# A change to a kernel

A Trainium2 kernel in Tile. Each change is traced through the code before it is run; then its result is given, and at the end why.

## The inputs

From the reference program:

~~~python
kernel_name = 'mk_adaln_d2_jaxref_r8_28c836'
~~~

The reference program's inputs, by name, type and shape:

~~~text
L0_attn_x: float32 [8, 256, 128]
L0_attn_w_qkv: float32 [384, 128]
L0_attn_w_gated: float32 [128, 128]
L0_attn_w_proj: float32 [128, 128]
L0_attn_gn_weight: float32 [128]
L0_attn_gn_bias: float32 [128]
L0_ffn_Wg: float32 [128, 8]
L0_ffn_W1: float32 [8, 128, 512]
L0_ffn_b1: float32 [8, 512]
L0_ffn_W2: float32 [8, 512, 128]
L0_ffn_b2: float32 [8, 128]
L0_c: float32 [8, 128]
L0_wmod: float32 [128, 768]
L1_attn_Wq: float32 [128, 128]
L1_attn_Wk: float32 [128, 128]
L1_attn_Wv: float32 [128, 128]
L1_attn_Wo: float32 [128, 128]
L1_ffn_router_w: float32 [8, 128]
L1_ffn_router_b: float32 [8]
L1_ffn_gate_w: float32 [8, 512, 128]
L1_ffn_up_w: float32 [8, 512, 128]
L1_ffn_down_w: float32 [8, 128, 512]
L1_c: float32 [8, 128]
L1_wmod: float32 [128, 768]
~~~

## The kernel

This version passes the check below. Parts that the changes do not touch are left out, as marked.

~~~python
from contextlib import ExitStack
import numpy as np
import concourse.bass as bass
import concourse.tile as tile
from concourse import mybir
from concourse.masks import make_causal_mask, make_identity
from concourse._compat import with_exitstack
FP = mybir.dt.float32
BF = mybir.dt.bfloat16
I32 = mybir.dt.int32
U32 = mybir.dt.uint32
AF = mybir.ActivationFunctionType
ALU = mybir.AluOpType
AX = mybir.AxisListType
P = 128
B, T, C = 8, 256, 128
NH, HD = 16, 8
NE, FF = 8, 512
NFC = FF // P
G = 4
GT = B * T // G
NTL = GT // P
HG = 2
HT = HG * NTL
NB = (2 * G * NTL * P + NE * (P - 1)) // P
EARLY = -(-(2 * HT * P - NE * (P - 1)) // P)
NS = (2 * HT * P + NE * (P - 1)) // P
LATE = NB - EARLY
CHUNKS = [(j, min(j + 3, EARLY)) for j in range(0, EARLY, 3)]
# ... lines 30 to 33 left out
AHEAD = 16
# ... lines 35 to 48 left out
def kernel_body(
# ... lines 50 to 60 left out
    l1_wr: bass.AP,
    l1_br: bass.AP,
    l1_ew: bass.AP,
    l1_c: bass.AP,
    l1_wmod: bass.AP,
    rope: bass.AP,
    headcols: bass.AP,
    headdiag: bass.AP,
    headpairs: bass.AP,
    out: bass.AP,
):
    nc = tc.nc
    const = ctx.enter_context(tc.tile_pool(name="const", bufs=1))
    ew = ctx.enter_context(tc.tile_pool(name="ew", bufs=6))
    wk = ctx.enter_context(tc.tile_pool(name="wk", bufs=2))
    sm = ctx.enter_context(tc.tile_pool(name="sm", bufs=3))
    ps = ctx.enter_context(tc.tile_pool(name="ps", bufs=2, space=bass.MemoryType.PSUM))
    def load(name, src, tag=None):
        t = const.tile(list(src.shape), FP, tag=tag or name, name=name)
# ... lines 80 to 82 left out
    x_view = x_in.rearrange("(g t p) c -> g p t c", p=P, t=NTL)
    out_view = out.rearrange("(g t p) c -> g p t c", p=P, t=NTL)
    xg.append(load("x0", x_view[0]))
    c0_sb = load("c0", l0_c)
    wmod0_sb = load("wmod0", l0_wmod, "wmod")
    w0_sb = load("w0", l0_w)
    rope_sb = load("rope", rope)
    for g in range(1, G):
        xg.append(load(f"x{g}", x_view[g]))
    cols_sb = load("cols", headcols)
    diag_sb = load("diag", headdiag)
    pairs_sb = load("pairs", headpairs)
    gn_sb = load("gn", l0_gn)
    wg_sb = load("wg", l0_wg)
    b2_sb = load("b2", l0_b2)
    c1_sb = load("c1", l1_c)
    wmod1_sb = load("wmod1", l1_wmod, "wmod")
    w1a_sb = load("w1a", l1_w)
    wr_sb = load("wr", l1_wr)
    br_sb = const.tile([P, NE], FP, tag="br", name="br_sb")
# ... lines 103 to 108 stand in the diff
    nc.vector.tensor_copy(ident16, ident)
    cmask = const.tile([P, P], BF, tag="cmask", name="cmask")
    make_causal_mask(nc, cmask, mask_val=-1e30)
    tri = const.tile([P, P], FP, tag="tri", name="tri")
    nc.gpsimd.memset(tri, 1.0)
    nc.gpsimd.affine_select(
        out=tri, in_=tri, compare_op=ALU.is_ge, fill=0.0, base=0,
        pattern=[[1, P]], channel_multiplier=-1,
    )
    mhalf = const.tile([P, NTL], FP, tag="mhalf", name="mhalf")
    nc.gpsimd.memset(mhalf, -0.5)
    iota = const.tile([P, NE], FP, tag="iota", name="iota")
    nc.gpsimd.iota(iota, pattern=[[1, NE]], base=0, channel_multiplier=0,
                   allow_small_or_imprecise_dtypes=True)
    before16 = const.tile([P, P], BF, tag="before16", name="before16")
    upto = const.tile([P, NE, NE], FP, tag="upto", name="upto")
    marks = const.tile([P, 2, NE, HT], FP, tag="marks", name="marks")
    row16 = const.tile([P, P], BF, tag="row16", name="row16")
    block = const.tile([P, NB], FP, tag="block", name="block")
    token_row = const.tile([P, 1], FP, tag="token_row", name="token_row")
# ... lines 129 to 134 stand in the diff
        vtiles.append(vzt)
        vz.append(vzt[:, : 4 * P].rearrange("p (j c) -> p j c", j=4))
        vd.append(
            vzt.rearrange("p (j x) -> p j x", x=P + HD)[:, :, :P]
            .rearrange("p j (i m) -> p j i m", i=4)[:, :, :, :HD]
        )
    ones16 = const.tile([P, P], BF, tag="ones16", name="ones16")
    zmax, tag_no = [], [0]
    for u in range(2):
        zmax.append(const.tile([P, 4, 4, 32], BF, tag=f"zmax{u}", name=f"zmax{u}"))
    def bank(tag, name):
        return ps.tile([P, 512], FP, tag=tag, name=name, bufs=NSC if tag == "sc" else 8 - NSC)
    sides = []
    def tick():
        for side in list(sides):
            if next(side, True):
                sides.remove(side)
    def hop(step):
        for _ in range(PACE.get(step, 1)):
            yield
    def ticks(step):
        for _ in range(PACE.get(step, 1)):
            tick()
    def settle():
        while sides:
            tick()
    def blanks():
# ... lines 162 to 166 left out
        nc.gpsimd.affine_select(
            out=before16, in_=before16, compare_op=ALU.is_gt, fill=0.0, base=0,
            pattern=[[1, P]], channel_multiplier=-1,
        )
        nc.gpsimd.memset(upto, 1.0)
        nc.gpsimd.affine_select(
            out=upto, in_=upto, compare_op=ALU.is_ge, fill=0.0, base=0,
            pattern=[[1, NE], [-1, NE]], channel_multiplier=0,
        )
        for half in range(2):
            nc.gpsimd.iota(marks[:, half], pattern=[[0, NE], [P, HT]], base=P - 1 + half,
                           channel_multiplier=0, allow_small_or_imprecise_dtypes=True)
        nc.gpsimd.iota(row16, pattern=[[1, P]], base=0, channel_multiplier=0,
                       allow_small_or_imprecise_dtypes=True)
        nc.gpsimd.iota(block, pattern=[[1, NB]], base=0, channel_multiplier=0,
                       allow_small_or_imprecise_dtypes=True)
# ... lines 183 to 191 stand in the diff
            nc.gpsimd.memset(z, 0.0)
    made = {}
    def modulation(layer, c_sb, wmod_sb):
        sc = const.tile([P, B], FP, tag=f"sc{layer}", name=f"sc{layer}")
        nc.scalar.activation(sc, c_sb, AF.Silu)
        yield from hop("mod.silu")
        pm = bank("sc", f"pmod{layer}")
        pmv = pm[:, : 4 * B].rearrange("p (s b) -> p s b", s=4)
        for s in range(4):
            nc.tensor.matmul(pmv[:, s, :], lhsT=wmod_sb[:, s, :], rhs=sc, start=True, stop=True)
        mod = const.tile([P, 4, B], FP, tag=f"mod{layer}", name=f"mod{layer}")
# ... lines 203 to 205 left out
        gates = const.tile([P, B, 2, P], FP, tag=f"gates{layer}", name=f"gates{layer}")
        rows = const.tile([P, B, 2, P], FP, tag="rows", name=f"rows{layer}")
        made[layer] = (mod, gates, rows)
        for b in range(0, B, 2):
            yield from hop("mod.next")
            if b % 4 == 0:
                scb = wk.tile([P, 4, P], FP, tag="hm", name=f"scb{layer}_{b}")
                nc.vector.tensor_copy(scb, sc[:, b : b + 4].unsqueeze(2).to_broadcast([P, 4, P]))
                yield from hop("mod.scb")
            pg = bank("sc", f"pg{layer}_{b}")
# ... lines 216 to 223 left out
            nc.scalar.activation(size, pg, AF.Abs, scale=2.0)
            nc.vector.scalar_tensor_tensor(
                gates[:, b : b + 2].rearrange("p b s c -> p (b s c)"),
                size, 0.5, sign, ALU.max, ALU.mult,
            )
            yield from hop("mod.rows")
            pr = bank("sc", f"pr{layer}_{b}")
# ... lines 231 to 236 left out
            nc.scalar.copy(rows[:, b : b + 2, 0, :], prv[:, :, 0, :])
            nc.scalar.activation(rows[:, b : b + 2, 1, :], prv[:, :, 1, :], AF.Identity, bias=1.0)
    def transposed(key, tiles):
        pt = bank("sc", f"pt_{key}")
        for t, src in enumerate(tiles):
            nc.tensor.transpose(pt[:, t * P : (t + 1) * P], src, ident)
        return pt
    def inv_std(key, var, n):
        ve = sm.tile([P, n], FP, tag=f"ve{n}", name=f"ve_{key}")
        nc.vector.tensor_scalar(ve, var, EPS, None, ALU.add)
        rstd = sm.tile([P, n], FP, tag=f"rstd{n}", name=f"rstd_{key}")
# ... lines 248 to 262 stand in the diff
                nc.vector.tensor_scalar(
                    xn[:, t, :], xg[g][:, t, :], mv[:, t, 0:1], rstd[:, t : t + 1],
                    ALU.subtract, ALU.mult,
# ... lines 266 to 277 stand in the diff
        for n in range(2):
            b = 2 * g + n
            nc.scalar.activation(
                hT[:, n * T : (n + 1) * T], pt[:, n * T : (n + 1) * T], AF.Identity,
# ... lines 282 to 288 stand in the diff
        return p
    def by_token(name, hT, w):
        p = bank("sc", name)
        pv = p.rearrange("p (t c) -> p t c", t=NTL)
        for t in range(NTL):
            nc.tensor.matmul(
                pv[:, t, :], lhsT=hT[:, t * P : (t + 1) * P], rhs=w, start=True, stop=True
            )
        return pv
    def add_gated(key, g, gates, which, y, tmp=None, add=nc.gpsimd):
        if tmp is None:
            tmp = wk.tile([P, NTL, P], FP, tag="t3", name=f"res_{key}", bufs=1)
        for n in range(2):
            gt = gates[:, 2 * g + n, which, :].unsqueeze(1).to_broadcast([P, 2, P])
            nc.vector.tensor_tensor(
                tmp[:, 2 * n : 2 * n + 2, :], y[:, 2 * n : 2 * n + 2, :], gt, ALU.mult
            )
        add.tensor_tensor(xg[g], xg[g], tmp, ALU.add)
    def masked(name, src):
        nc.gpsimd.affine_select(
            out=src, in_=src, compare_op=ALU.is_ge, fill=0.0, base=0,
            pattern=[[0, 4], [1, P]], channel_multiplier=-1,
        )
    def placed(name, tag, src):
        z = wk.tile([P, 4, T], FP, tag=tag, name=name)
        for j in range(4):
            col = cols_sb[:, 0, j : j + 1]
            if j % 2 == 0:
                nc.scalar.activation(z[:, j, :], src, AF.Copy, scale=col)
            else:
                nc.gpsimd.tensor_scalar(z[:, j, :], src, col, 1.0, ALU.mult, ALU.mult)
# ... lines 320 to 323 left out
    routed, halfway = {}, {}
    def route(layer, half, ready, wr, bias):
        key = f"r{layer}_{half}"
        sh = [P, HT, NE]
        both = sm.tile([P, HT + 1, NE], BF, tag="both", name=f"both_{key}", bufs=2)
        nc.gpsimd.memset(both[:, HT, :], 0.0)
        lg = sm.tile(sh, FP, tag="lg", name=f"lg_{key}", bufs=2)
        mx = sm.tile(sh, FP, tag="mx", name=f"mx_{key}", bufs=2)
        mi = sm.tile(sh, U32, tag="mi", name=f"mi_{key}", bufs=2)
        for u in range(HG):
            g = HG * half + u
            while g not in ready:
                yield
            tiles = slice(u * NTL, (u + 1) * NTL)
            got = []
            hm = wk.tile([P, NTL, P], FP, tag="hm", name=f"hm_{key}_{u}")
            yield from modulated_norm(f"{key}_{u}", g, layer, SB, CB, got, hm)
            (hT,) = got
            p = bank("sc", f"plg_{key}_{u}")
            pv = p[:, : NTL * NE].rearrange("p (t e) -> p t e", t=NTL)
            for t in range(NTL):
# ... lines 345 to 351 stand in the diff
            if bias is None:
                nc.vector.tensor_copy(lg[:, tiles, :], pv)
            else:
                nc.vector.tensor_tensor(
                    lg[:, tiles, :], pv, bias.unsqueeze(1).to_broadcast([P, NTL, NE]), ALU.add
                )
# ... lines 358 to 364 stand in the diff
        for k in range(2):
            nc.vector.tensor_tensor(
                pick[:, k], iota.unsqueeze(1).to_broadcast(sh),
                at[:, k, :].unsqueeze(2).to_broadcast(sh), ALU.is_equal,
            )
        nc.vector.tensor_tensor(both[:, :HT, :], pick[:, 0], pick[:, 1], ALU.add)
# ... lines 371 to 377 stand in the diff
        for t in range(HT):
            nc.tensor.matmul(
                pc[:, t + 1 :, :], lhsT=ones16,
# ... lines 381 to 391 stand in the diff
            base2 = sm.tile([P, NE], FP, tag="base2", name=f"base2_{key}", bufs=1)
            past = sm.tile([P, 3, NE], FP, tag="past", name=f"past_{key}", bufs=1)
            known = sm.tile([P, NS], FP, tag="known", name=f"known_{key}", bufs=1)
            halfway[layer] = (left, base2, past, known)
        else:
# ... lines 397 to 403 stand in the diff
            nc.vector.tensor_tensor(total, count, left, ALU.add)
            count = total
        nc.vector.tensor_tensor(
            big, count.unsqueeze(2).to_broadcast([P, NE, HT]), marks[:, half], ALU.is_gt
        )
        need = sm.tile([P, NE], FP, tag="need", name=f"need_{key}", bufs=2)
        nc.vector.tensor_reduce(need, big, AX.X, ALU.add)
        nc.vector.tensor_tensor(big, upto, need.unsqueeze(1).to_broadcast([P, NE, NE]), ALU.mult)
        ends = sm.tile([P, NE], FP, tag="ends", name=f"ends_{key}", bufs=2)
        nc.vector.tensor_reduce(ends, big, AX.X, ALU.add)
# ... lines 414 to 420 stand in the diff
            all_full = ends[:, NE - 1 : NE]
            nc.vector.tensor_tensor(step, iota, ends, ALU.subtract)
            nc.vector.tensor_scalar(step, step, all_full, float(P), ALU.add, ALU.mult)
            nc.vector.scalar_tensor_tensor(
                over, need.unsqueeze(1).to_broadcast(sh), float(P), pos[:, :HT, :],
                ALU.mult, ALU.is_le,
            )
            nc.vector.tensor_tensor(
                over, over, step.unsqueeze(1).to_broadcast(sh), ALU.mult
            )
            nc.vector.scalar_tensor_tensor(
                at_slot, first.unsqueeze(1).to_broadcast(sh), float(P), pos[:, :HT, :],
                ALU.mult, ALU.add,
            )
        else:
            nc.vector.tensor_tensor(step, first, iota, ALU.subtract)
            nc.vector.tensor_scalar(step, step, float(NE - 1), float(P), ALU.add, ALU.mult)
            nc.vector.tensor_tensor(
                over, pos[:, :HT, :], left.unsqueeze(1).to_broadcast(sh), ALU.add
            )
            nc.vector.scalar_tensor_tensor(
                over, over, float(P), step.unsqueeze(1).to_broadcast(sh), ALU.is_ge, ALU.mult
            )
            nc.vector.tensor_tensor(
                at_slot, pos[:, :HT, :], base2.unsqueeze(1).to_broadcast(sh), ALU.add
            )
        nc.vector.tensor_tensor(at_slot, at_slot, over, ALU.add)
        mine = wk.tile([P, 2, HT, NE], FP, tag="mine", name=f"mine_{key}", bufs=1)
        nc.vector.tensor_tensor(
            mine, pick, at_slot.unsqueeze(1).to_broadcast([P, 2, HT, NE]), ALU.mult
        )
        slot_f = sm.tile([P, 2, HT], FP, tag="slf", name=f"slf_{key}", bufs=2)
        nc.vector.tensor_reduce(slot_f, mine, AX.X, ALU.add)
        slot = sm.tile([P, 2, HT], I32, tag="slot", name=f"slot_{key}")
        nc.vector.tensor_copy(slot, slot_f)
        row = sm.tile([P, 2, HT], I32, tag="row", name=f"row_{key}", bufs=2)
        nc.vector.tensor_tensor(row, slot, low_bits, ALU.bitwise_and)
        part = sm.tile([P, 2, 2, HT], FP, tag="part", name=f"part_{key}")
# ... lines 459 to 465 stand in the diff
        if half == 0:
            nc.vector.tensor_scalar(behind[:, 0, :], ends, token_row[:, 0:1], None, ALU.is_le)
            nc.vector.tensor_reduce(ex_f, behind[:, 0, :], AX.X, ALU.add)
            nc.vector.tensor_copy(ex, ex_f)
        else:
            nc.vector.tensor_tensor(past[:, 2, :], past[:, 2, :], ends, ALU.add)
            nc.vector.tensor_scalar(behind, past, token_row[:, 0:1], None, ALU.is_le)
# ... lines 473 to 479 stand in the diff
        )[..., :n_blocks]
        nc.vector.tensor_tensor(
            owner[:, 1],
            block[:, lo : lo + n_blocks].unsqueeze(1).unsqueeze(1).to_broadcast(per),
            part[:, 0].unsqueeze(3).to_broadcast(per), ALU.is_equal,
        )
        nc.vector.tensor_scalar(owner[:, 0], owner[:, 1], token_row[:, 0:1], None, ALU.mult)
# ... lines 487 to 493 stand in the diff
                for k in range(2):
                    hot = sm.tile([P, P], BF, tag="hot", name=f"hot_{key}_{k}_{t}", bufs=4)
                    nc.vector.tensor_scalar(
                        hot, row16, part[:, 1, k, t : t + 1], None, ALU.is_equal
                    )
                    hots.append(hot)
            if t == 2:
                pown = bank("sc", f"pown_{key}")[:, : 2 * n_blocks].rearrange(
                    "p (i j) -> p i j", i=2
                )
            if t >= 2:
                for k in range(2):
                    nc.tensor.matmul(
                        pown, lhsT=hots[2 * (t - 2) + k], rhs=owner[:, :, k, t - 2, :],
# ... lines 508 to 522 stand in the diff
            nc.vector.tensor_copy(past[:, 0, :], ends)
            nc.vector.tensor_scalar(past[:, 1, :], iota, all_full, 1.0, ALU.add, ALU.add)
# ... lines 525 to 539 stand in the diff
        j = gathered.get(layer, 0)
        q = CHUNK_OF[j]
        t = j - CHUNKS[q][0]
        if t == 0:
            raw[layer, q] = wk.tile(
                [P, NTL, P], FP, tag="xr", name=f"xr_{layer}_{q}", bufs=AHEAD // NTL
            )
        half = int(j >= EARLY)
        token = routed[layer, half][4]
        col = j - half * EARLY
        gathered[layer] = j + 1
        nc.gpsimd.indirect_dma_start(
            out=raw[layer, q][:, t, :], out_offset=None,
            in_=xs[: HT * P, :] if half == 0 else xs[:, :],
# ... lines 554 to 564 stand in the diff
            a, b = CHUNKS[q]
            while gathered[layer] < b:
                if known_rows(layer, gathered[layer]):
                    gather(layer)
                else:
                    tick()
            n = b - a
            key = f"{layer}_{q}"
            xr = raw[layer, q]
            pt = transposed(f"s{key}", [xr[:, t, :] for t in range(n)])
            xT = wk.tile([P, NTL, P], FP, tag="t2", name=f"xT_{key}")
            nc.scalar.copy(xT[:, :n, :].rearrange("p t c -> p (t c)"), pt[:, : n * P])
            return xT
        full = []
        def matrices(j):
            ex = routed[layer, int(j >= EARLY)][3]
            src = blob[bass.ds(
                nc.sync.value_load(ex[j : j + 1, 0:1], min_val=0, max_val=NE - 1), 1
# ... lines 583 to 587 left out
            nc.sync.dma_start(out=we[:, : 2 * FF], in_=src[:, : 2 * FF])
            wd = wk.tile([P, FF], FP, tag="a", name=f"wd_{layer}_{j}", bufs=8)
            nc.sync.dma_start(out=wd, in_=src[:, 2 * FF :])
            return we, wd
        def leave(j, w2, h, yr):
            py = bank("sc", f"py_{layer}_{j}")[:, :P]
            for fc in range(NFC):
                nc.tensor.matmul(
                    py, lhsT=h[:, fc, :], rhs=w2[:, fc * C : (fc + 1) * C],
                    start=(fc == 0), stop=(fc == NFC - 1),
# ... lines 598 to 651 stand in the diff
            if at < HT:
                if t == 0:
                    accs.append(wk.tile([P, NTL, P], FP, tag="y0", name=f"acc_{key}_{u}"))
                yk = wk.tile([P, 2, P], FP, tag="yk", name=f"yk_{key}_{at}", bufs=4)
                yks[at] = yk
                for k in range(2):
                    nc.gpsimd.indirect_dma_start(
                        out=yk[:, k, :], out_offset=None,
                        in_=ys[: NS * P, :] if half == 0 else ys[:, :],
                        in_offset=bass.IndirectOffsetOnAxis(
                            ap=slot[:, k, at : at + 1], axis=0
# ... lines 663 to 672 stand in the diff
                            pw[:NE, j * P : (j + 1) * P], gw[:, 0, u * NTL + j, :], ident
                        )
                    gwT = wk.tile([P, GT], FP, tag="t3", name=f"gwT_{key}_{u}", bufs=1)[:NE, :]
                    nc.scalar.copy(gwT, pw[:NE, :])
                yk, acc = yks[at - 2], accs[u]
# ... lines 678 to 684 stand in the diff
                acc[:, t, :], yk[:, 1, :], w[:, 1, at - 2 : at - 1], acc[:, t, :],
                ALU.mult, ALU.add,
            )
# ... lines 688 to 700 stand in the diff
        t1 = wk.tile([P, 2, T], FP, tag="t1", name=f"{name}_1")
        t2 = wk.tile([P, 2, T], FP, tag="t2", name=f"{name}_2")
        for dst, wt, i in ((t1, w, tab), (t2, ws, tab + 1)):
            p = by_channel(f"p{name}{i}", wt, hT).rearrange("p (b t) -> p b t", b=2)
            nc.vector.tensor_tensor(
                dst, p, rope_sb[:, i, :].unsqueeze(1).to_broadcast([P, 2, T]), ALU.mult
            )
        r = wk.tile([P, GT], FP, tag=name[0] + "r", name=name)
        nc.gpsimd.tensor_tensor(r.rearrange("p (b t) -> p b t", b=2), t1, t2, ALU.add)
        return r
    def retention(groups, finished):
        grp, row = {}, {}
        rows = [(g, n) for g in groups for n in range(2)]
        def project(g):
# ... lines 715 to 717 left out
            (hT,) = got
            qr = rotated(f"q{key}", WQ, WQS, hT, 0)
            yield from hop("a0.q")
            kr = rotated(f"k{key}", WK, WKS, hT, 2)
            yield from hop("a0.k")
            v = wk.tile([P, NTL, P], FP, tag="v0", name=f"v_{key}")
            nc.scalar.copy(v, by_token(f"pv_{key}", hT, WV))
            y = wk.tile([P, 2, T], FP, tag="y0", name=f"y_{key}")
            S = wk.tile([P, 2, P], FP, tag="S", name=f"S_{key}")
            grp[g] = (hT, qr, kr, v, S, y)
            yield from hop("a0.v")
            pk = bank("sc", f"pk_{key}")
# ... lines 730 to 734 left out
            pS = bank("sc", f"pS_{key}")
# ... lines 736 to 744 left out
        def place(at):
# ... lines 746 to 749 left out
        def scores(at, c):
# ... lines 751 to 754 left out
            for i in range(4):
                part = slice(32 * i, 32 * i + 32)
                sc = bank("sc", f"rs_{g}_{n}_{c}_{i}").rearrange("p (j t) -> p j t", j=4)
                nc.tensor.matmul(
                    sc, lhsT=kr[part, t0 : t0 + P], rhs=z[part, :, c * P : (c + 1) * P],
# ... lines 760 to 773 left out
        def sums(at, c, as_):
# ... lines 775 to 783 left out
            for j in range(4):
                for i in range(4):
                    part = slice(32 * i, 32 * i + 32)
# ... lines 787 to 794 left out
        def normed(g, n):
            yield from hop("n.begin")
            key = f"a0_{g}"
            hT, y = grp[g][0], grp[g][5]
# ... lines 799 to 826 left out
            rstd = inv_std(f"gn{key}", pq[:, 0:2], 2)
# ... lines 828 to 845 left out
        for step, _ in enumerate(project(groups[0])):
# ... lines 847 to 849 left out
        for at, (g, n) in enumerate(rows):
# ... lines 851 to 868 left out
        for half in range(2):
# ... lines 870 to 884 left out
    class Attention:
# ... lines 886 to 933 left out
        def maxima(self, at, c, k):
            g, n = self.rows[at]
            row = self.row[at]
# ... lines 937 to 939 left out
            for i in range(4):
                sc = bank("sc", f"sm_{tag}_{i}").rearrange("p (j s) -> p j s", j=4)
                if k == c:
                    nc.tensor.matmul(
                        sc, lhsT=ident16, rhs=cmask.unsqueeze(1).to_broadcast([P, 4, P]),
# ... lines 945 to 948 left out
            for i in range(4):
                part = slice(32 * i, 32 * i + 32)
# ... lines 951 to 975 left out
                pt = ps.tile([P, 4, P], BF, tag="sc", name=f"pz_{g}_{n}_{c}", bufs=NSC)
# ... lines 977 to 984 left out
        def weights(self, at, c, k):
# ... lines 986 to 989 left out
            for i in range(4):
                part = slice(32 * i, 32 * i + 32)
                sc = bank("sc", f"se_{tag}_{i}").rearrange("p (j t) -> p j t", j=4)
# ... lines 993 to 995 left out
            for i in range(4):
                part = slice(32 * i, 32 * i + 32)
# ... lines 998 to 1008 left out
        def sums(self, at, c, k, es):
            g, n = self.rows[at]
            row = self.row[at]
# ... lines 1012 to 1067 left out
        def run(self):
            last = None
            rows = self.rows
            for at in range(len(rows)):
# ... lines 1072 to 1074 left out
                for r, (c, k) in enumerate(ROUNDS):
# ... lines 1076 to 1081 left out
                    ticks("att.maxima")
# ... lines 1083 to 1085 left out
                    if r == 0 and prep < len(rows):
                        self.place_k(prep)
                    if r == 1 and nxt < len(rows):
                        self.place_q(nxt)
                    ticks("att.sums")
            self.sums(*last)
    def hidden1(tag, we, xT):
        pg = bank("sc", f"pg_{tag}").rearrange("p (f t) -> p f t", f=NFC)
        pu = bank("sc", f"pu_{tag}").rearrange("p (f t) -> p f t", f=NFC)
        for i, p in enumerate((pg, pu)):
            for fc in range(NFC):
# ... lines 1097 to 1100 left out
        sg = wk.tile([P, NFC, P], FP, tag="t1", name=f"sg_{tag}")
        nc.scalar.activation(sg, pg, AF.Silu)
        h = wk.tile([P, NFC, P], FP, tag="hs", name=f"h_{tag}", bufs=3)
        nc.vector.tensor_tensor(h, pu, sg, ALU.mult)
        return h
    with tc.manual_schedule():
        sides.append(modulation(0, c0_sb, wmod0_sb))
        sides.append(blanks())
        kept, mixed, attended = set(), set(), set()
        def routing(half, *rest):
            yield from route(rest[0], half, *rest[1:])
            if half == 0:
                yield from begun(rest[0])
        for half in range(2):
            sides.append(routing(half, 0, kept, wg_sb, None))
        retention(range(G), kept.add)
        while 0 not in begin:
            tick()
        def later_modulation():
            while (0, 1) not in routed:
                yield
            yield from modulation(1, c1_sb, wmod1_sb)
# ... lines 1123 to 1133 stand in the diff
        while 1 not in begin:
# ... lines 1135 to 1142 stand in the diff
    p = np.arange(P)
    head, dim = p // HD, p % HD
    half = (dim // 2 * 2).astype(f)
    t = np.arange(T, dtype=f)
    inv_freq = (f(1.0) / f(10000.0) ** (half / f(HD))).astype(f)
    angle = (inv_freq[:, None] * t[None, :]).astype(np.float64)
    cos, sin = np.cos(angle), np.sin(angle)
    base = ((half + f(0.4) * f(HD)) / f(1.4 * HD)).astype(np.float64)
    power = (np.arange(T) - T // 2) / 512.0
    scale = base[:, None] ** power[None, :]
# ... lines 1153 to 1155 left out
    fq = scale * decay
    fk = HD**-0.5 / (scale * decay)
    rope = np.stack([cos * fq, sign * sin * fq, cos * fk, sign * sin * fk], axis=1).astype(f)
    place = (head[:, None] % 4 == np.arange(4)[None, :]).astype(np.float64)
    cols = np.stack([place, place * HD**-0.5], axis=1).astype(f)
    same = (head[:, None] == head[None, :]).astype(np.float64)
    diag = np.stack([same, same / HD], axis=1).astype(f)
    pairs = np.zeros((P, 2, 2, P))
    for c in range(P):
        at = 32 * (c // 32) + 16 * (c // HD % 2)
# ... lines 1166 to 1168 left out
def _laid_out(i):
    a = {k: np.asarray(v) for k, v in i.items()}
    pairs = np.arange(C) ^ 1
    wq, wk, wv = np.split(a["L0_attn_w_qkv"], 3, axis=0)
    l0_w = [wq.T, wq[pairs].T, wk.T, wk[pairs].T, wv.T, a["L0_attn_w_gated"].T, a["L0_attn_w_proj"].T]
    l1_w = [a[f"L1_attn_{n}"].T for n in ("Wq", "Wk", "Wv", "Wo")]
    def mods(w):
        return w.reshape(C, 6, C)[:, list(MOD_ORDER), :]
    return {
        "x_in": a["L0_attn_x"].reshape(B * T, C),
        "l0_w": np.stack(l0_w, axis=1),
        "l0_gn": np.stack([a["L0_attn_gn_weight"], a["L0_attn_gn_bias"]], axis=1),
        "l0_wg": a["L0_ffn_Wg"],
        "l0_ew": np.concatenate(
# ... lines 1183 to 1187 left out
            axis=2,
# ... lines 1189 to 1195 left out
        "l1_ew": np.concatenate(
# ... lines 1197 to 1201 left out
            axis=2,
# ... lines 1203 to 1207 left out
def kernel(**inputs):
# ... lines 1209 to 1212 left out
    for name, a in _laid_out(inputs).items():
        a = np.ascontiguousarray(a)
        arrays[f"in_{name}_dram"] = a
        args.append(
            nc.dram_tensor(
# ... lines 1218 to 1220 left out
    args.append(nc.dram_tensor("out_0_dram", (B * T, C), FP, kind="ExternalOutput").ap())
# ... lines 1222 to 1225 left out
~~~

## The check

Each version is built for the chip and then run in the instruction-level simulator with its race detector on. The run must end, and the outputs must be finite and agree with the reference within bounds. A version can fail by a data race, a semaphore race, a deadlock, NaN or inf, wrong values, a read of memory that it has not written, or a refusal by the build. The simulator fills memory that was never written with NaN and refuses most reads of bytes that still belong to an earlier tile. Tile gives a tile its slot at its first write; tiles of one tag take their slots in the order in which the code first writes them, while other ready work may be reordered; a deadlock over slots is found when the kernel is built. The race detector takes semaphore waits and drains, with what follows from them, as order. Queue order serves between TensorE's matmuls and transposes, except in the row-tile case below; on another engine it does not order a compute instruction's write after an earlier compute instruction's read, whatever the distance. It also counts as data races, when nothing orders them, two engines on one PSUM bank and 32-partition quadrant, reads included; two matmuls from different row tiles of one tiling mode into one bank and quadrant; and two Pool instructions in which different Q7 cores both read or both write the same 16 partitions, the cores being counted from each operand's start partition. A wait on an engine's compute instruction covers its earlier compute instructions. Most reads of SBUF or PSUM bytes last written under another tensor's name are refused, padding included.

## Change 1, to the kernel above

~~~diff
--- before.py
+++ after.py
@@ -103,6 +103,7 @@
     nc.sync.dma_start(out=br_sb, in_=l1_br.partition_broadcast(P))
     xs = tc.dram_tile([G * GT, C], FP, name="xs")
     ys = tc.dram_tile([NB * P, C], FP, name="ys")
+    yt = tc.dram_tile([NB * P + 2 * G * GT, C], FP, name="yt")
     ident = const.tile([P, P], FP, tag="ident", name="ident")
     make_identity(nc, ident)
     ident16 = const.tile([P, P], BF, tag="ident16", name="ident16")
@@ -129,6 +130,8 @@
     token_tile = const.tile([P, 2, 2, HT], FP, tag="token_tile", name="token_tile")
     low_bits = const.tile([P, 2, HT], I32, tag="low_bits", name="low_bits")
     seven = const.tile([P, 1], I32, tag="seven", name="seven")
+    slot_no = const.tile([P, NB], FP, tag="slot_no", name="slot_no")
+    token_bits = const.tile([P, LATE], I32, tag="token_bits", name="token_bits")
     vz, vd, vtiles = [], [], []
     for t in range(NTL):
         vzt = const.tile([P, 4 * (P + HD)], FP, tag=f"vz{t}", name=f"vz{t}")
@@ -183,9 +186,13 @@
         nc.gpsimd.iota(token_row, pattern=[[0, 1]], base=0, channel_multiplier=1,
                        allow_small_or_imprecise_dtypes=True)
         for half in range(2):
-            nc.gpsimd.iota(token_tile[:, half], pattern=[[0, 2], [1, HT]], base=half * HT,
-                           channel_multiplier=0, allow_small_or_imprecise_dtypes=True)
+            nc.gpsimd.iota(token_tile[:, half], pattern=[[2 * HT, 2], [1, HT]],
+                           base=NB + half * HT, channel_multiplier=0,
+                           allow_small_or_imprecise_dtypes=True)
         nc.gpsimd.iota(low_bits, pattern=[[0, 2], [0, HT]], base=P - 1, channel_multiplier=0)
+        nc.gpsimd.iota(slot_no, pattern=[[P, NB]], base=0, channel_multiplier=1,
+                       allow_small_or_imprecise_dtypes=True)
+        nc.gpsimd.iota(token_bits, pattern=[[0, LATE]], base=2 * HT * P - 1, channel_multiplier=0)
         nc.gpsimd.iota(seven, pattern=[[0, 1]], base=NE - 1, channel_multiplier=0)
         yield from hop("blanks")
         for z in zmax:
@@ -248,15 +255,16 @@
         nc.gpsimd.tensor_tensor(rstd, ve, mhalf[:, :n], ALU.pow)
         return rstd
     def modulated_norm(key, g, layer, shift, scale, got, hm=None):
+        part = key[: 4 if key[0] == "r" else 2]
         st = sm.tile([P, NTL, 6], FP, tag="lnst", name=f"lnst_{key}", bufs=2)
         mv = sm.tile([P, NTL, 2], FP, tag="lnmv", name=f"lnmv_{key}")
         for t in range(NTL):
             nc.vector.bn_stats(st[:, t, :], xg[g][:, t, :])
-        yield from hop(f"{key[:2]}.stats")
+        yield from hop(f"{part}.stats")
         for t in range(NTL):
             nc.vector.bn_aggr(mv[:, t, :], st[:, t, :])
         rstd = inv_std(key, mv[:, :, 1], NTL)
-        yield from hop(f"{key[:2]}.rstd")
+        yield from hop(f"{part}.rstd")
         xn = wk.tile([P, NTL, P], FP, tag="xn", name=f"xn_{key}")
         for n in range(2):
             for t in (2 * n, 2 * n + 1):
@@ -266,12 +274,12 @@
                 )
             if hm is not None:
                 b, rows = 2 * g + n, made[layer][2]
-                part = hm[:, 2 * n : 2 * n + 2, :]
+                rows_n = hm[:, 2 * n : 2 * n + 2, :]
                 sc, sh = (rows[:, b, i, :].unsqueeze(1).to_broadcast([P, 2, P]) for i in (1, 0))
-                nc.gpsimd.tensor_tensor(part, xn[:, 2 * n : 2 * n + 2, :], sc, ALU.mult)
-                nc.gpsimd.tensor_tensor(part, part, sh, ALU.add)
-            yield from hop(f"{key[:2]}.xn")
-        yield from hop(f"{key[:2]}.turn")
+                nc.gpsimd.tensor_tensor(rows_n, xn[:, 2 * n : 2 * n + 2, :], sc, ALU.mult)
+                nc.gpsimd.tensor_tensor(rows_n, rows_n, sh, ALU.add)
+            yield from hop(f"{part}.xn")
+        yield from hop(f"{part}.turn")
         pt = transposed(key, [xn[:, t, :] for t in range(NTL)])
         hT = wk.tile([P, GT], FP, tag="hT", name=f"hT_{key}", bufs=3)
         mod = made[layer][0]
@@ -282,7 +290,7 @@
                 bias=mod[:, shift, b : b + 1], scale=mod[:, scale, b : b + 1],
             )
         got.append(hT)
-        yield from hop(f"{key[:2]}.hT")
+        yield from hop(f"{part}.hT")
     def by_channel(name, w, hT):
         p = bank("sc", name)
         nc.tensor.matmul(p, lhsT=w, rhs=hT, start=True, stop=True)
@@ -345,7 +353,7 @@
                 nc.tensor.matmul(
                     pv[:, t, :], lhsT=hT[:, t * P : (t + 1) * P], rhs=wr, start=True, stop=True
                 )
-            yield from hop(f"r{layer}.logits")
+            yield from hop(f"{key}.logits")
             nc.scalar.dma_start(
                 out=xs.rearrange("(g t p) c -> g p t c", p=P, t=NTL)[g], in_=hm
             )
@@ -358,7 +366,7 @@
             for t in range(u * NTL, (u + 1) * NTL):
                 nc.vector.max(mx[:, t, :], lg[:, t, :])
                 nc.vector.max_index(mi[:, t, :], mx[:, t, :], lg[:, t, :])
-            yield from hop(f"r{layer}.top")
+            yield from hop(f"{key}.top")
         at = sm.tile([P, 2, HT], FP, tag="at", name=f"at_{key}", bufs=2)
         nc.vector.tensor_copy(at, mi[:, :, 0:2].rearrange("p t k -> p k t"))
         pick = wk.tile([P, 2, HT, NE], FP, tag="pick", name=f"pick_{key}")
@@ -371,7 +379,7 @@
         w = sm.tile([P, 4, HT], FP, tag="w2", name=f"w2_{key}")
         d, e = w[:, 2, :], w[:, 3, :]
         nc.vector.tensor_tensor(d, mx[:, :, 1], mx[:, :, 0], ALU.subtract)
-        yield from hop(f"r{layer}.both")
+        yield from hop(f"{key}.both")
         nc.scalar.activation(e, d, AF.Exp)
         pc = bank("sc", f"pc_{key}")[:, : (HT + 1) * NE].rearrange("p (t e) -> p t e", e=NE)
         nc.tensor.matmul(pc, lhsT=before16, rhs=both, start=True, stop=False, skip_group_check=True)
@@ -381,11 +389,11 @@
                 rhs=both[:, t, :].unsqueeze(1).to_broadcast([P, HT - t, NE]),
                 start=False, stop=(t == HT - 1), skip_group_check=True,
             )
-        yield from hop(f"r{layer}.count")
+        yield from hop(f"{key}.count")
         nc.vector.tensor_scalar(d, e, 1.0, None, ALU.add)
         nc.vector.reciprocal(w[:, 0, :], d)
         nc.vector.tensor_tensor(w[:, 1, :], e, w[:, 0, :], ALU.mult)
-        pos = sm.tile([P, HT + 1, NE], FP, tag="pos", name=f"pos_{key}", bufs=2)
+        pos = sm.tile([P, HT + 1, NE], FP, tag="pos", name=f"pos_{key}", bufs=1)
         nc.vector.tensor_copy(pos, pc)
         if half == 0:
             left = sm.tile([P, NE], FP, tag="left", name=f"left_{key}", bufs=1)
@@ -397,7 +405,7 @@
             while layer not in halfway:
                 yield
             left, base2, past, known = halfway[layer]
-        big = sm.tile([P, NE, NE], FP, tag="big", name=f"big_{key}", bufs=2)
+        big = sm.tile([P, NE, NE], FP, tag="big", name=f"big_{key}", bufs=1)
         count = pos[:, HT, :]
         if half == 1:
             total = sm.tile([P, NE], FP, tag="total", name=f"total_{key}", bufs=1)
@@ -414,7 +422,7 @@
         first = sm.tile([P, NE], FP, tag="first", name=f"first_{key}", bufs=2)
         nc.vector.tensor_tensor(first, ends, need, ALU.subtract)
         step = sm.tile([P, NE], FP, tag="step", name=f"step_{key}", bufs=2)
-        yield from hop(f"r{layer}.ends")
+        yield from hop(f"{key}.ends")
         at_slot = sm.tile(sh, FP, tag="lg", name=f"as_{key}", bufs=2)
         over = sm.tile(sh, FP, tag="over", name=f"over_{key}", bufs=1)
         if half == 0:
@@ -459,7 +467,7 @@
         nc.vector.tensor_copy(part[:, 1], row)
         nc.vector.tensor_tensor(part[:, 0], slot_f, part[:, 1], ALU.subtract)
         nc.vector.tensor_scalar(part[:, 0], part[:, 0], 1.0 / P, None, ALU.mult)
-        yield from hop(f"r{layer}.part")
+        yield from hop(f"{key}.part")
         ex = sm.tile([P, 1], I32, tag="ex", name=f"ex_{key}")
         ex_f = sm.tile([P, 1], FP, tag="exf", name=f"exf_{key}", bufs=1)
         behind = sm.tile([P, 3, NE], FP, tag="behind", name=f"behind_{key}", bufs=1)
@@ -473,7 +481,7 @@
             nc.vector.tensor_reduce(ex_f, behind, AX.XY, ALU.add)
             nc.vector.tensor_scalar(ex, ex_f, float(3 * NE - 1), None, ALU.min)
             nc.vector.tensor_tensor(ex, ex, seven, ALU.bitwise_and)
-        lo, n_blocks = ((0, NS), (EARLY, LATE))[half]
+        lo, n_blocks, fills = ((0, NS, EARLY), (EARLY, LATE, LATE))[half]
         per = [P, 2, HT, n_blocks]
         owner = wk.tile(
             [P, 2, 2, HT, LATE], BF, tag="owner", name=f"owner_{key}", bufs=1
@@ -487,7 +495,7 @@
         nc.vector.tensor_tensor(
             owner[:, 1], owner[:, 1], token_tile[:, half].unsqueeze(3).to_broadcast(per), ALU.mult
         )
-        yield from hop(f"r{layer}.owner")
+        yield from hop(f"{key}.owner")
         hots = []
         for t in range(HT + 2):
             if t < HT:
@@ -508,15 +516,32 @@
                         start=(t == 2 and k == 0), stop=(t == HT + 1 and k == 1),
                     )
             if t % 2 == 1:
-                yield from hop(f"r{layer}.hot")
-        token = sm.tile([P, LATE], I32, tag="token", name=f"token_{key}")
+                yield from hop(f"{key}.hot")
+        token = sm.tile([P, LATE], I32, tag="token", name=f"token_{key}", bufs=2)[:, :fills]
+        place = None
         low = sm.tile([P, LATE], FP, tag="low", name=f"low_{key}", bufs=1)[:, :n_blocks]
-        nc.vector.tensor_copy(low, pown[:, 0, :])
         if half == 0:
+            nc.vector.tensor_copy(low, pown[:, 0, :])
             nc.vector.scalar_tensor_tensor(
                 known, pown[:, 1, :], float(P), low, ALU.mult, ALU.add
             )
-            nc.vector.tensor_copy(token[:, :EARLY], known[:, :EARLY])
+        else:
+            n = NS - EARLY
+            nc.vector.tensor_tensor(low[:, :n], pown[:, 0, :n], known[:, EARLY:], ALU.add)
+            nc.vector.tensor_copy(low[:, n:], pown[:, 0, n:])
+            nc.vector.scalar_tensor_tensor(
+                low, pown[:, 1, :], float(P), low, ALU.mult, ALU.add
+            )
+        who = sm.tile([P, LATE], FP, tag="who", name=f"who_{key}", bufs=1)[:, :fills]
+        nc.vector.tensor_tensor(
+            who, (known, low)[half][:, :fills], slot_no[:, lo : lo + fills], ALU.max
+        )
+        if layer == 1:
+            place = sm.tile([P, LATE], I32, tag="place", name=f"place_{key}", bufs=2)[:, :fills]
+            nc.vector.tensor_copy(place, who)
+        nc.vector.tensor_scalar(token, who, float(-NB * P), None, ALU.add)
+        nc.vector.tensor_tensor(token, token, token_bits[:, :fills], ALU.bitwise_and)
+        if half == 0:
             nc.vector.scalar_tensor_tensor(left, need, -float(P), pos[:, HT, :], ALU.mult, ALU.add)
             nc.vector.tensor_scalar(base2, iota, all_full, float(P), ALU.add, ALU.mult)
             nc.vector.tensor_tensor(base2, base2, left, ALU.add)
@@ -525,15 +550,10 @@
             nc.vector.tensor_scalar(
                 past[:, 2, :], all_full.to_broadcast([P, NE]), float(NE), None, ALU.add
             )
-        else:
-            n = NS - EARLY
-            nc.vector.tensor_tensor(low[:, :n], low[:, :n], known[:, EARLY:], ALU.add)
-            nc.vector.scalar_tensor_tensor(
-                token, pown[:, 1, :], float(P), low, ALU.mult, ALU.add
-            )
-        yield from hop(f"r{layer}.token")
-        routed[layer, half] = (slot, w, pick, ex, token)
+        yield from hop(f"{key}.token")
+        routed[layer, half] = (slot, w, pick, ex, token, place)
     raw, begin, gathered = {}, set(), {}
+    written, read = [], []
     def known_rows(layer, j):
         return (layer, int(j >= EARLY)) in routed
     def gather(layer):
@@ -554,11 +574,12 @@
             in_offset=bass.IndirectOffsetOnAxis(ap=token[:, col : col + 1], axis=0),
         )
     def begun(layer):
-        for j in range(EARLY):
+        while gathered.get(layer, 0) < EARLY:
             gather(layer)
-            if j == CHUNKS[0][1] - 1:
+            if gathered[layer] == CHUNKS[0][1]:
                 begin.add(layer)
             yield from hop("begun")
+    paced = const.tile([1, 1], FP, tag="paced", name="paced")
     def experts(layer, blob, hidden, half_left):
         ys_view = ys.rearrange("(j p) c -> p j c", p=P)
         def turn(q):
@@ -598,54 +619,115 @@
                 )
             a, b = CHUNKS[CHUNK_OF[j]]
             nc.vector.tensor_copy(yr[:, j - a, :], py)
-            if j == b - 1:
+            if layer == 1:
+                full.append((j, j + 1, yr[:, j - a : j - a + 1, :]))
+            elif j == b - 1:
                 full.append((a, b, yr))
+        def scatter(j, yr):
+            half = int(j >= EARLY)
+            col = j - half * EARLY
+            nc.gpsimd.tensor_copy(paced, yr[0:1, 0, 0:1])
+            inst = nc.gpsimd.indirect_dma_start(
+                out=yt[:, :],
+                out_offset=bass.IndirectOffsetOnAxis(
+                    ap=routed[layer, half][5][:, col : col + 1], axis=0
+                ),
+                in_=yr[:, 0, :], in_offset=None,
+            )
+            for other in written:
+                tc.declare_no_dep(inst.ins, other, reason="no two slots share a row")
+            written.append(inst.ins)
+            if j >= NS:
+                for other in read:
+                    tc.declare_no_dep(inst.ins, other, reason="rows of the other half")
         def store():
             for a, b, yr in full:
+                if layer == 1:
+                    scatter(a, yr)
+                    if b == NS:
+                        half_left()
+                    continue
                 nc.scalar.dma_start(out=ys_view[:, a:b, :], in_=yr[:, : b - a, :])
                 if b == NS:
                     half_left()
             full.clear()
         xT = {0: turn(0)}
         hiddens = []
-        def onward(j):
+        def onward(j, h):
             b = gathered[layer]
             if b < NB and known_rows(layer, b) and CHUNK_OF[b] < CHUNK_OF[j] + AHEAD // NTL:
+                nc.gpsimd.tensor_copy(paced, h[0:1, NFC - 1, 0:1])
                 gather(layer)
         for j in range(NB):
             q = CHUNK_OF[j]
             a, b = CHUNKS[q]
-            onward(j)
             if j == a:
                 yr = wk.tile([P, NTL, P], FP, tag="yr", name=f"yr_{layer}_{q}")
             we, w2 = matrices(j)
             h = hidden(f"{layer}_{j}", we, xT[q][:, j - a, :])
-            ticks(f"e{layer}.hidden")
+            stage = f"e{layer}_{(j >= EARLY) + (j >= NS)}"
+            if gathered[layer] < j + 2 * NTL:
+                onward(j, h)
+            ticks(f"{stage}.hidden")
             store()
             if len(hiddens) == PACE.get(f"e{layer}.behind", 1):
                 leave(*hiddens.pop(0))
-            onward(j)
-            ticks(f"e{layer}.leave")
+            onward(j, h)
+            ticks(f"{stage}.leave")
             if j == min(a + 2, b - 1) and q + 1 < len(CHUNKS):
                 xT[q + 1] = turn(q + 1)
             hiddens.append((j, w2, h, yr))
         for more in hiddens:
             leave(*more)
         store()
-    def combined(layer, half, finished, add=nc.gpsimd):
-        key = f"c{layer}_{half}"
-        slot, w, pick, _, _ = routed[layer, half]
-        yield from hop(f"c{layer}.begin")
-        gates = made[layer][1]
-        if layer == 0:
-            gw = wk.tile([P, 2, HT, NE], FP, tag="mine", name=f"gw_{key}", bufs=1)
+    def summed(half, finished, add=nc.gpsimd):
+        key = f"c1_{half}"
+        w = routed[1, half][1]
+        yt_view = yt[NB * P :, :].rearrange("(k t p) c -> p k t c", k=2, p=P)
+        yield from hop(f"{key}.begin")
+        units, accs = [], []
+        for at in range(HT // 2):
+            yk = wk.tile([P, 2, 2, P], FP, tag="xr", name=f"yk_{key}_{at}", bufs=AHEAD // NTL)
+            t = half * HT + 2 * at
             for k in range(2):
-                nc.vector.tensor_tensor(
-                    gw[:, k], pick[:, k], w[:, k, :].unsqueeze(2).to_broadcast([P, HT, NE]),
-                    ALU.mult,
-                )
-            nc.vector.tensor_tensor(gw[:, 0], gw[:, 0], gw[:, 1], ALU.add)
-            yield from hop("c0.gw")
+                inst = nc.sync.dma_start(out=yk[:, k], in_=yt_view[:, k, t : t + 2, :])
+                if half == 0:
+                    for other in written[NS:]:
+                        tc.declare_no_dep(inst.ins, other, reason="rows of the other half")
+                    read.append(inst.ins)
+            units.append(yk)
+            yield from hop(f"{key}.load")
+        yield from hop(f"{key}.loaded")
+        for at in range(HT):
+            u, t = divmod(at, NTL)
+            if t == 0:
+                acc = wk.tile([P, NTL, P], FP, tag="y0", name=f"acc_{key}_{u}")
+            yk = units[at // 2]
+            nc.scalar.activation(
+                acc[:, t, :], yk[:, 0, at % 2, :], AF.Copy, scale=w[:, 0, at : at + 1]
+            )
+            nc.vector.scalar_tensor_tensor(
+                acc[:, t, :], yk[:, 1, at % 2, :], w[:, 1, at : at + 1], acc[:, t, :],
+                ALU.mult, ALU.add,
+            )
+            yield from hop(f"{key}.scale")
+            if t == NTL - 1:
+                g = HG * half + u
+                add_gated(f"{key}_{u}", g, made[1][1], 1, acc, acc, add)
+                yield from hop(f"{key}.out")
+                finished(g)
+    def combined(half, finished):
+        key = f"c0_{half}"
+        slot, w, pick, _, _, _ = routed[0, half]
+        yield from hop(f"{key}.begin")
+        gates = made[0][1]
+        gw = wk.tile([P, 2, HT, NE], FP, tag="mine", name=f"gw_{key}", bufs=1)
+        for k in range(2):
+            nc.vector.tensor_tensor(
+                gw[:, k], pick[:, k], w[:, k, :].unsqueeze(2).to_broadcast([P, HT, NE]), ALU.mult
+            )
+        nc.vector.tensor_tensor(gw[:, 0], gw[:, 0], gw[:, 1], ALU.add)
+        yield from hop(f"{key}.gw")
         yks, accs = {}, []
         for at in range(HT + 2):
             u, t = divmod(at, NTL)
@@ -663,10 +745,10 @@
                         ),
                     )
                     if k == 0:
-                        yield from hop(f"c{layer}.gather")
+                        yield from hop(f"{key}.gather")
             if at >= 2:
                 u, t = divmod(at - 2, NTL)
-                if layer == 0 and t == NTL - 2:
+                if t == NTL - 2:
                     pw = bank("sc", f"pw_{key}_{u}")
                     for j in range(NTL):
                         nc.tensor.transpose(
@@ -678,7 +760,7 @@
                 nc.scalar.activation(
                     acc[:, t, :], yk[:, 0, :], AF.Copy, scale=w[:, 0, at - 2 : at - 1]
                 )
-            yield from hop(f"c{layer}.scale")
+            yield from hop(f"{key}.scale")
             if at < 2:
                 continue
             nc.vector.scalar_tensor_tensor(
@@ -688,13 +770,10 @@
             if t < NTL - 1:
                 continue
             g = HG * half + u
-            if layer == 0:
-                pb = by_token(f"pb_{key}_{u}", gwT, b2_sb)
-                yield from hop("c0.b2")
-                nc.vector.tensor_tensor(acc, acc, pb, ALU.add)
-            add_gated(f"{key}_{u}", g, gates, 1, acc, acc, add)
-            if layer == 1:
-                yield from hop("c1.out")
+            pb = by_token(f"pb_{key}_{u}", gwT, b2_sb)
+            yield from hop(f"{key}.b2")
+            nc.vector.tensor_tensor(acc, acc, pb, ALU.add)
+            add_gated(f"{key}_{u}", g, gates, 1, acc, acc)
             finished(g)
     WQ, WQS, WK, WKS, WV, WG, WP = (w0_sb[:, i, :] for i in range(7))
     def rotated(name, w, ws, hT, tab):
@@ -1123,11 +1202,11 @@
         sides.append(later_modulation())
         attn = Attention(range(G), mixed, attended.add)
         def prepared():
-            sides.append(combined(0, 0, mixed.add))
+            sides.append(combined(0, mixed.add))
             sides.append(attn.opening())
         experts(0, l0_ew, hidden0, prepared)
         settle()
-        sides.append(combined(0, 1, mixed.add))
+        sides.append(combined(1, mixed.add))
         for half in range(2):
             sides.append(routing(half, 1, attended, wr_sb, br_sb))
         attn.run()
@@ -1135,8 +1214,8 @@
             tick()
         def leaves(queue):
             return lambda g: queue.dma_start(out=out_view[g], in_=xg[g])
-        experts(1, l1_ew, hidden1, lambda: sides.append(combined(1, 0, leaves(nc.scalar))))
-        sides.append(combined(1, 1, leaves(nc.sync), nc.vector))
+        experts(1, l1_ew, hidden1, lambda: sides.append(summed(0, leaves(nc.scalar))))
+        sides.append(summed(1, leaves(nc.sync), nc.vector))
         settle()
 def _constants():
     f = np.float32
~~~

### Trace

1. Hunks in order.
- New DRAM tile `yt`, `NB*P + 4096` rows.
- New consts `slot_no` [P,NB] FP and `token_bits` [P,LATE] I32.
- `token_tile` now holds `NB + 16k + 8*half + t`; iotas for the new consts.
- `modulated_norm` and `route`: hop keys renamed (`r1.x` becomes `r1_0.x`), local `part` renamed `rows_n`.
- Tags `pos` and `big` go from 2 bufs to 1, `token` from 3 to 2; `fills` added.
- New tiles `who`, `place`; `token` is derived by subtract and mask.
- `begun` loops on `gathered`; const `paced` [1,1] added.
- Layer 1 scatters each block into `yt` by `place`, with `declare_no_dep`.
- `onward` moves after `hidden` and gains a Pool copy; tick keys become `e{layer}_{stage}`.
- New `summed` loads `yt` on the sync queue into tag `xr`; `combined` serves layer 0 only.
- Call sites updated.

2. Constants: NTL=4, HT=8, NB=5112//128=39, EARLY=ceil(1032/128)=9, NS=3064//128=23, LATE=30, `AHEAD // NTL`=4.

3. Are the slot codes exact? `owner` is BF; `token_tile` spans 39 to 39+16+8+7=70 and `token_row` 0 to 127, all exact in bf16. A filled slot gives 128*(39+16k+8*half+t)+row, between 4992 and 9087, inside the 9088 rows of `yt`. `slot_no` tops at 38*128+127=4991, so `ALU.max` keeps every filled code and gives an empty slot its own row below 4992. All scatter rows are distinct. `yt_view` splits `(k t p)` with t=16, matching `16k + 8*half + t`.

4. Are gather indices in bounds? Filled: `who - 4992` = 2048k + token; the mask 2047 leaves the token. Half 0 uses `fills`=9 columns and `xs[:1024]`. At most 8*127 of 2048 picks sit outside full blocks, so blocks 0 to 8 are full and tokens stay below 1024. In half 1 an empty slot gives a negative int32, masked into 0..2047 of `xs[:, :]`, which is all written once half 1 is routed. `low[:, :14]` adds `known[:, 9:]` (14 columns), `low[:, 14:]` is copied from `pown`; each instruction has one PSUM input. Closed by the mask line.

5. Is `yt` written before it is read? Half 0 picks lie in blocks below 23 (`known` has NS columns). `half_left()` fires after `scatter(22)`, when `written` has 23 entries; half 0 loads waive only `written[NS:]`. Blocks from 23 on carry half 1 codes or own-slot rows, disjoint from t<8. Half 1 loads waive nothing. The Trainium skill, "DMA: Bandwidth & Descriptors", says DMA completion is not FIFO per issuing engine. Whether Tile keeps all 23 writers after the waivers between them is builder behaviour that the printed lines do not show; a possible race, at run time only.

6. `paced`: Pool copies from partition 0 of SBUF tiles `h` and `yr` to partition 0; core 0 only, both sources written earlier in code. `h[0:1, 3, 0:1]` fits the 3-D indexing `h[:, fc, :]` in `leave`.

7. Reduced bufs. `pos` of half 0 is last read by the `left` line; half 1 writes `pos` only after groups 2 and 3 are ready and two norms have run. An overlap needs half 0 to be still running then; the tick counts of `retention` and `Attention` are left out. `big` is dead after `ends`. `token` layer 1 half 0 reuses the slot of layer 0 half 0, whose gathers ended at block 8. `place` has two tiles in two slots.

8. Space: added 160+128+32+128+256=704 B, freed 288+256+128=672 B, net +32 B per partition. The total cannot be formed from the printed lines.

9. Pacing. `PACE` is defined in left-out lines and no hunk touches it. The keys `c1_0.begin`, `c1_0.load`, `e1_2.hidden`, `e1_2.leave` are introduced by this diff, so `PACE.get(step, 1)` gives 1 unless the old table held names that the old code never used. Each trip of `j` then gives `summed` two steps.

10. Does tag `xr` (4 slots) hold both users? `summed` writes `yk` units 0 to 3 in its first loop and reads none until after `loaded`. The later `CHUNKS` are left out; chunks hold at most NTL=4 blocks and one ends at 23 (`b == NS` in layer 0), taken here as [23,27), [27,31), [31,35), [35,39). With `behind`=1, `leave(22)` runs at j=23 and `scatter(22)` at j=24. `onward` catches up two per trip until `gathered` = j+8, then one per trip.
- j=24: leave tick passes `begin`. Live raw: [27,31), [31,35).
- j=25: `yk0`, `yk1` take the two free slots; `turn` frees [27,31).
- j=26: `yk2` takes that slot; block 34 is gathered into [31,35); the leave tick issues `yk3`. All four slots are held: [31,35), `yk0`, `yk1`, `yk2`.
- j=27: `loaded`, then at=0; `gather(35)` asks for yet another slot.
- j=28: at=1, the last read of `yk0`. j=29: `turn` of [31,35).
No release of an `xr` slot is written before `yk3`. The count does not hang on the chunk sizes: four unread units plus one unturned chunk make five tiles. With `behind`=2 the overflow falls on `gather(35)` at j=27. The guard `CHUNK_OF[b] < CHUNK_OF[j] + AHEAD // NTL` counts raw chunks only.

11. Does the shortage close a cycle? The `yk3` load is `nc.sync.dma_start`, and `matrices(27)` (`value_load`, `we`, `wd`) follows it on the same queue. `yk0` is released by the ScalarE `AF.Copy` and VectorE `scalar_tensor_tensor` of at=0 and 1, written after `hidden1` of j=27, whose `Silu` and multiply stand ahead on those engines and need `we` of block 27. Another release, the `turn` transposes at j=29, stands on TensorE behind the matmuls of blocks 27 to 29. The Trainium skill, "PSUM — Partial Sum Buffer", gives ScalarE and VectorE strict FIFO queues and matmuls in program order. All of this is written inside `tc.manual_schedule()`; in written order `yk3` needs a release that needs `matrices(27)`, which sits behind `yk3`. If the scheduler lifts `matrices(27)` and `matrices(28)` over the blocked load, the cycle may open; the guard in `onward` and the `paced` copies are written for fixed order.

12. `summed(1, ...)` starts after `experts`; its units take slots as half 0 units are consumed, and tag `y0` alternates two accumulators. No fault on its own.

13. Weighing. Indices, bounds and operands close in steps 3, 4 and 6. The slot cycle of steps 10 and 11 would be found when the kernel is built, ahead of the possible `yt` race of step 5; the 32 B growth is a small chance of refusal. The escape routes are reordering on the sync queue or a long `c1_0.begin` pace already in the table. The forecast is a deadlock over `xr` slots.

Verdict before the run: it deadlocks (chance of passing: 33 in 100).

### Result

The version deadlocked.

~~~text
DeadlockException: Deadlock detected!
Tile xr_1_10_7076 (needed by I-7079, InstDMACopy from kernel.py::571) is waiting for a slot of tag 'xr' of pool 'wk' (bufs=4); all of that tag's slots are held by xr_1_9_6894, yk_c1_0_0_7014, yk_c1_0_1_7031, yk_c1_0_2_7062.
If the tiles on a line above must be live at the same time, raise bufs= for their tag or give some of them another tag.
  line 1301, in kernel: with tile.TileContext(nc) as tc:
~~~

## Trying a fix

Step 10 found this fault, in its `gather(35)` branch: `xr_1_10` is the chunk that starts at block 35, and the four slots are held by `xr_1_9` and units `yk_c1_0_0` to `yk_c1_0_2` of `summed(0, ...)`, none of which has been read yet.

~~~diff
--- before.py
+++ after.py
@@ -686,27 +686,29 @@
         yt_view = yt[NB * P :, :].rearrange("(k t p) c -> p k t c", k=2, p=P)
         yield from hop(f"{key}.begin")
-        units, accs = [], []
-        for at in range(HT // 2):
-            yk = wk.tile([P, 2, 2, P], FP, tag="xr", name=f"yk_{key}_{at}", bufs=AHEAD // NTL)
-            t = half * HT + 2 * at
-            for k in range(2):
-                inst = nc.sync.dma_start(out=yk[:, k], in_=yt_view[:, k, t : t + 2, :])
+        units = []
+        for step in range(HT + 2):
+            if step < HT:
+                yk = wk.tile([P, 2, P], FP, tag="yk", name=f"yk_{key}_{step}", bufs=4)
+                inst = nc.sync.dma_start(out=yk, in_=yt_view[:, :, half * HT + step, :])
                 if half == 0:
                     for other in written[NS:]:
                         tc.declare_no_dep(inst.ins, other, reason="rows of the other half")
                     read.append(inst.ins)
-            units.append(yk)
-            yield from hop(f"{key}.load")
-        yield from hop(f"{key}.loaded")
-        for at in range(HT):
+                units.append(yk)
+                yield from hop(f"{key}.load")
+            if step < 2:
+                continue
+            if step == 2:
+                yield from hop(f"{key}.loaded")
+            at = step - 2
             u, t = divmod(at, NTL)
             if t == 0:
                 acc = wk.tile([P, NTL, P], FP, tag="y0", name=f"acc_{key}_{u}")
-            yk = units[at // 2]
+            yk = units[at]
             nc.scalar.activation(
-                acc[:, t, :], yk[:, 0, at % 2, :], AF.Copy, scale=w[:, 0, at : at + 1]
+                acc[:, t, :], yk[:, 0, :], AF.Copy, scale=w[:, 0, at : at + 1]
             )
             nc.vector.scalar_tensor_tensor(
-                acc[:, t, :], yk[:, 1, at % 2, :], w[:, 1, at : at + 1], acc[:, t, :],
+                acc[:, t, :], yk[:, 1, :], w[:, 1, at : at + 1], acc[:, t, :],
                 ALU.mult, ALU.add,
             )
@@ -1216,4 +1218,5 @@
             return lambda g: queue.dma_start(out=out_view[g], in_=xg[g])
         experts(1, l1_ew, hidden1, lambda: sides.append(summed(0, leaves(nc.scalar))))
+        settle()
         sides.append(summed(1, leaves(nc.sync), nc.vector))
         settle()
~~~

Tag `xr` holds only raw chunks again. The units use tag `yk` at its old size and four slots; at most three are live, because each token is consumed two loads later. The added `settle()` only writes what is left of half 0 before half 1, and since tag `yk` keeps its size, no space is added. The main risks are the unproven edges from all scatters to the `yt` loads, which the deadlock did not let the check reach, and the 32 B growth of the change. Chance of passing: 70 in 100.

The patched version passed the check.

The pass confirms that moving the units out of `xr` removes the deadlock and that no race on `yt` shows; it was not run on a chip. The patch cures the fault. It gives up loading every unit of a half before the first read. `settle()` adds no wait on an engine: it only writes what is left of half 0 before half 1, so the halves use the `yk` slots in turn. Whether anything is left by then depends on the left-out `PACE`, and no run tested that line alone. Block 35 rests on left-out `CHUNKS`.

## Why change 1 failed

The rule is in the message's advice: tiles live at the same time need that many `bufs`, or another tag. Before the change `xr` held only raw chunks, bounded by `CHUNK_OF[b] < CHUNK_OF[j] + AHEAD // NTL`, and `combined` took its tiles from `tag="yk"`. That guard counts no units of `summed`, which were all to be loaded before the first of them was read.

On a chip. The build stops while the instructions are being ordered, so no program exists and nothing reaches a chip.

The trace in hindsight. Step 10 decided it, on guessed `CHUNKS` and `PACE` values; the guessed [31,35) and [35,39) would be chunks 9 and 10.

Its main timeline, "the leave tick issues `yk3`" as the fifth tile, is false: the waiter is `xr_1_10`, which matches its side case, "the overflow falls on `gather(35)` at j=27". `PACE` is left out, so `behind`=2 is not confirmed.

Step 11's "`matrices(27)`, which sits behind `yk3`" falls with it: on that count the weights behind the blocked load are likely those of `matrices(28)`.

The result settles step 11's doubt: reordering opened no escape. Step 5's race did not appear in the patched version, which keeps the `declare_no_dep` calls, and the 32 B growth of step 8 was not refused.

To carry over. When new tiles borrow a tag that a concurrently stepped loop still fills, count the tiles of both users that are live at once against `bufs`. Check whether the existing look-ahead guard counts the newcomers, and whether any release is written before the tile that overflows.
